# A change to a kernel

A Trainium2 kernel in raw Bass. Each change is traced through the code before it is run; then its result is given, and at the end why.

## The inputs

From the reference program:

~~~python
kernel_name = 'mk_decoder_preln_d2_seqx_r8_7fca3c'
~~~

The reference program's inputs, by name, type and shape:

~~~text
x: float32 [4, 256, 128]
ctx_1024: float32 [4, 256, 128]
mask_BxS2_ik0: int32 [4, 256]
L0_attn_wq: float32 [128, 128]
L0_attn_wk: float32 [128, 128]
L0_attn_wv: float32 [128, 128]
L0_xattn_Wq: float32 [128, 128]
L0_xattn_Wk: float32 [128, 128]
L0_xattn_Wv: float32 [128, 128]
L0_xattn_Wo: float32 [128, 128]
L0_xattn_W_bias: float32 [256, 256]
L0_ffn_w_gate: float32 [8, 128]
L0_ffn_w_in: float32 [8, 512, 128]
L0_ffn_w_out: float32 [8, 128, 512]
L1_attn_Wq: float32 [128, 128]
L1_attn_bq: float32 [128]
L1_attn_Wk: float32 [128, 128]
L1_attn_bk: float32 [128]
L1_attn_Wv: float32 [128, 128]
L1_attn_bv: float32 [128]
L1_attn_Wo: float32 [128, 128]
L1_attn_bo: float32 [128]
L1_xattn_WQ: float32 [128, 128]
L1_xattn_WK: float32 [128, 128]
L1_xattn_WV: float32 [128, 128]
L1_xattn_WO: float32 [128, 128]
L1_ffn_Wg: float32 [4, 128, 4]
L1_ffn_bg: float32 [4, 4]
L1_ffn_W1: float32 [4, 128, 512]
L1_ffn_b1: float32 [4, 512]
L1_ffn_W2: float32 [4, 512, 128]
L1_ffn_b2: float32 [4, 128]
~~~

## The kernel

This version passes the check below. Parts that the changes do not touch are left out, as marked.

~~~python
import concourse.bass as bass
from concourse import mybir
from contextlib import ExitStack
B, T, D = 4, 256, 128
H, DH = 16, 8
P = 128
NT = B * T // P
TPB = T // P
HALF = B * T // 2
HPG = 4
G = H // HPG
QUAD = P // HPG
MAXROW = 3 * DH
E0, F0 = 8, 512
E1, F1, R1 = 4, 512, 4
FC = F1 // P
LN_EPS, Z_EPS = 1e-5, 1e-6
class OwnOrder:
    def __init__(self, engine, semaphore):
        self.engine, self.semaphore, self.base, self.n = engine, semaphore, 0, 0
    def mark(self, instruction):
        instruction.then_inc(self.semaphore, 1)
        self.n += 1
    def wait(self):
        self.engine.wait_ge(self.semaphore, self.base + self.n)
    def step(self, instruction):
        self.mark(instruction)
        self.wait()
# ... lines 29 to 34 left out
def decoder_kernel(nc, w, out):
# ... lines 36 to 39 left out
    with ctx:
        def sb(name, shape, dt=f32):
            return ctx.enter_context(nc.sbuf_tensor(name, shape, dt))
        def sem(name):
            return ctx.enter_context(nc.semaphore(name))
        x = sb("x", [P, NT, D])
        ident = sb("ident", [P, P])
        identb = sb("identb", [P, P], bf16)
# ... lines 48 to 53 stand in the diff
        tie1 = sb("tie1", [P, E1, E1])
        wgate0 = sb("wgate0", [P, E0])
        wi0 = sb("wi0", [P, E0, F0 // P, D])
        wo0 = sb("wo0", [P, E0, F0 // P, D])
        wqkv1 = sb("wqkv1", [P, 3, D])
        bqkv1 = sb("bqkv1", [P, 3, D])
        wo1 = sb("wo1", [P, D])
# ... lines 61 to 70 left out
        v1_tok = sb("v1_tok", [P, NT, D])
# ... lines 72 to 99 left out
        xnT = sb("xnT", [P, B * T])
        big = sb("big", [P, 8192])
        bigr = sb("bigr", [P, 8192], f32r)
        ps = ctx.enter_context(nc.psum_tensor("ps", [P, 8, 512], f32))
# ... lines 104 to 108 left out
        rot2 = tuple(big[:, n:n + 1024].rearrange("p (a n) -> p a n", a=2) for n in (1024, 7168))
        ctx_max = big[:, 6144:6912].rearrange("p (m k d) -> p m k d", m=3, k=TPB)
# ... lines 111 to 114 left out
        km = bigr[:, 4096:8192].rearrange("p (h t) -> p h t", h=H)
        vaug = sb("vaug", [P, TPB, H, QUAD])
        nmax = sb("nmax", [P, TPB, G, P])
        prob = big[:, 0:4096].rearrange("p (s n) -> p s n", s=8)
        oT = big[:, 6144:7168].rearrange("p (g t) -> p g t", g=G)
        gt, eqt = (xn[:, n:n + 4, :].rearrange("p n d -> p (n d)") for n in (0, 4))
        we0 = big[:, 7168:8192].rearrange("p (e d) -> p e d", e=E0)
        ratio = big[:, 4096:5120]
        gate_q = big[:, 0:1024]
# ... lines 124 to 139 stand in the diff
        ghi = bigr[:, 0:4096].rearrange("p (u c n) -> p u c n", u=2, c=FC)
        glo = bigr[:, 4096:8192].rearrange("p (u c n) -> p u c n", u=2, c=FC)
        xhi, xlo = k1hi, k1lo
        oN = sb("oN", [P, TPB, D])
        odif = sb("odif", [P, TPB, D])
        vmean = sb("vmean", [P, B, D])
        mxq = sb("mxq", [P, 2, 2 * TPB, 32])
# ... lines 147 to 159 left out
        S = {}
        def s(name):
            if name not in S:
                S[name] = sem(name)
            return S[name]
        LAYERS = ("at0", "xa0", "ff0", "at1", "xa1", "ff1")
        def ln(L, each):
            return each * LAYERS.index(L)
        block = ctx.enter_context(nc.Block())
        def wait(engine, semaphore, value):
            if not isinstance(value, int) or value > 0:
                engine.wait_ge(semaphore, value)
# ... lines 172 to 176 left out
        def pipelined(engine, step, before_first=None, before_loop=None, beside={}):
# ... lines 178 to 197 left out
        def _(sp):
            def load(name, dst, src):
                sp.dma_start(dst, src).then_inc(s("ld_" + name), 16)
            load("x", x[:, :, :], w["x"].rearrange("(n p) d -> p n d", p=P))
            load("w0", w0[:, :, :], w["w0"])
            load("rope", rope[:, :, :], w["rope"])
            load("sel", sel, w["sel"])
            load("sel", one_row[:, :], w["one_row"])
            load("xa0", wx0[:, :, :], w["wx0"])
            load("xa0", wbiasT[:, :, :], w["wbiasT"])
            load("gate0", wgate0[:, :], w["wgate0"])
            load("gate0", tie0[:, :, :], w["tie0"].partition_broadcast(P))
            load("at1", wqkv1[:, :, :], w["wqkv1"])
            load("at1", bqkv1[:, :, :], w["bqkv1"].partition_broadcast(P))
            load("at1", wo1[:, :], w["wo1"])
            load("at1", bo1[:, :], w["bo1"].partition_broadcast(P))
# ... lines 214 to 219 stand in the diff
            load("xa1", mask_i[:, :], w["mask"])
            load("ff1", wg1[:, :, :], w["wg1"])
            load("ff1", bg1[:, :, :], w["bg1"].partition_broadcast(P))
            load("ff1", b1[:, :, :], w["b1"])
            load("ff1", b2[:, :], w["b2"])
            load("ff1", tie1[:, :, :], w["tie1"].partition_broadcast(P))
            load("ff1", sel_e[:, :, :], w["sel_e"])
            load("ff0", wi0[:, :, :, :], w["wi0"])
            load("ff0", wo0[:, :, :, :], w["wo0"])
            def attention_keys(L):
                def keys(b, g):
# ... lines 231 to 233 left out
                    sp.wait_ge(s(L + "_s"), H * b + HPG * g + HPG)
                    for j in range(HPG):
                        rows = slice(QUAD * j, QUAD * j + QUAD)
# ... lines 237 to 247 left out
            attention_keys("xa1")
            rows = out.rearrange("(n p) d -> p n d", p=P)
            for hf in range(2):
                n = slice(4 * hf, 4 * hf + 4)
                sp.wait_ge(s("final"), hf + 1)
                sp.dma_start(rows[:, n, :], x[:, n, :]).then_inc(s("stored"), 16)
            sp.wait_ge(s("stored"), 32)
        @block.gpsimd
        def _(pool):
            own = OwnOrder(pool, s("pool_own"))
            pool.sem_inc(s("ff1_pad"), 2)
            pool.memset(halfs[:, :], -0.5).then_inc(s("const"), 1)
            pool.memset(mean_w[:, :], 1.0 / T).then_inc(s("const"), 1)
            pool.memset(nmax[:, :, :, :], 0.0).then_inc(s("const"), 1)
            pool.memset(vaug[:, :, :, :], 0.0).then_inc(s("const"), 1)
            pool.memset(km[:, :, :].bitcast(f32), 0.0).then_inc(s("const"), 1)
# ... lines 264 to 281 stand in the diff
                pool.wait_ge(s("at0_rot"), 4 + 2 * (n + 1))
                pool.tensor_tensor(rot1[1][:, a, :], rot1[1][:, a, :], rot2[1][:, a, :], ALU.add).then_inc(s("at0_sum1"), 1)
            pool.wait_ge(s("ctx_mx"), 1)
            for k in range(TPB):
                pool.tensor_tensor(ek[:, k, :, :], ek[:, k, :, :],
                                   ctx_max[:, 2, k:k + 1, :].broadcast_to([P, B, D]), ALU.subtract).then_inc(s("ctx_kd"), 1)
# ... lines 288 to 294 left out
            attention_values("at0", v_tok)
            pool.wait_ge(s("ctx_ek"), 1)
            pool.tensor_tensor(ekv[:, :, :, :], ek[:, :, :, :], ekv[:, :, :, :], ALU.mult).then_inc(s("ctx_ekv"), 1)
            def ratios(hf):
# ... lines 299 to 301 left out
                pool.tensor_tensor(ratio[:, c], ratio[:, c], weights[:, c], ALU.mult).then_inc(s("xa0_rat"), 1)
# ... lines 303 to 307 left out
            def weights_rest(e):
                pool.wait_ge(s("w1_hi"), e + 1)
                pool.tensor_tensor(w1lo[:, e, :], w1f[:, e, :], w1hi[:, e, :].bitcast(f32), ALU.subtract
                                   ).then_inc(s("w1_lo"), 1)
                pool.tensor_tensor(w2lo[:, e, :, :], w2f[:, e, :, :], w2hi[:, e, :, :].bitcast(f32), ALU.subtract
                                   ).then_inc(s("w1_lo"), 1)
            weights_rest(0)
            for n in range(NT):
                pool.wait_ge(s("ff0_pa"), n + 1)
                pool.wait_ge(s("ff0_pd"), n + 1)
                pool.tensor_tensor(prod[:, n % 2, 0:4, :], prod[:, n % 2, 0:4, :], prod[:, n % 2, 4:8, :], ALU.add
# ... lines 319 to 352 stand in the diff
            def round_(r):
                for u in range(2 * E1):
                    U, hf = 2 * E1 * r + u, u // E1
                    c = slice(hf * HALF, hf * HALF + HALF)
                    pool.wait_ge(s("ff1_cmb"), 2 + U + 1)
                    pool.wait_ge(s("ff1_pad"), 2 + U)
                    pool.tensor_tensor(cur[:, c], cur[:, c], yw[:, u % 2, :], ALU.add).then_inc(s("ff1_pad"), 1)
            with pool.Fori(0, R1) as r:
                round_(r)
        @block.scalar
        def _(act):
            for L in ("at0", "xa1"):
# ... lines 365 to 374 left out
            def evacuate_xnT(L, hf, bank=None):
                act.wait_ge(s("ln_xT"), ln(L, 2) + hf + 1)
                act.activation(xnT[:, hf * HALF:hf * HALF + HALF], ps[:, bank or 6 + hf, :], ACT.Copy
                               ).then_inc(s("ln_xnT"), 1)
            def context(tiles):
                for n in tiles:
# ... lines 381 to 384 left out
                    act.activation(v1_tok[:, n, :], ps[:, 4 + n % 2, 2 * D:3 * D], ACT.Copy).then_inc(s("ctx_ev"), 1)
            def stacked_keys(L, b, gg, bank=7):
                act.wait_ge(s(L + "_kstk"), 2 * b + gg + 1)
                for g in (2 * gg, 2 * gg + 1):
                    wait(act, s(L + "_km%d" % g), 16 * HPG * b)
                act.activation(ks[:, 2 * gg:2 * gg + 2, :], ps[:, bank, :].rearrange("p (g t) -> p g t", g=2),
                               ACT.Identity, bias=one_row[:, :]).then_inc(s(L + "_ksev"), 1)
# ... lines 392 to 402 left out
            for hf in range(2):
                act.wait_ge(s("at0_v"), hf + 1)
                act.activation(v_tok[:, 4 * hf:4 * hf + 4, :], ps[:, 6 + hf, :].rearrange("p (n d) -> p n d", d=D),
                               ACT.Copy).then_inc(s("at0_vev"), 1)
# ... lines 407 to 410 left out
            def before_at0_scores():
                rotated(1)
                act.wait_ge(s("ctx_kd"), TPB)
                act.activation(ek[:, :, :, :], ek[:, :, :, :], ACT.Exp).then_inc(s("ctx_ek"), 1)
                act.wait_ge(s("ctx_kd"), TPB + 1)
                act.activation(expbT[:, :, :], expbT[:, :, :], ACT.Exp).then_inc(s("ctx_ek"), 1)
            def evacuate_aft_sums(hf):
                c = slice(hf * HALF, hf * HALF + HALF)
                act.wait_ge(s("xa0_dn"), 2 * hf + 1)
                act.activation(weights[:, c], ps[:, 2 * hf, :], ACT.Copy).then_inc(s("xa0_dne"), 1)
                act.wait_ge(s("xa0_dn"), 2 * hf + 2)
                act.activation(ratio[:, c], ps[:, 2 * hf + 1, :], ACT.Copy, scale=0.5).then_inc(s("xa0_dne"), 1)
            def attention(L, causal):
# ... lines 424 to 427 left out
                def step(k, b, follow):
                    if follow is None and not causal and k == AFT_STEP + 1:
                        evacuate_aft_sums(0)
                    if 7 <= k < H + 7:
                        h = k - 7
                        if there(b):
                            act.wait_ge(s(L + "_s"), H + H * b + h + 1)
                            if h % HPG == 0:
                                act.wait_ge(s(L + "_pv"), G + G * b + h // HPG - 1)
                            c = slice(P if causal else 0, TPB * T)
                            act.activation(prob[:, h % 8, c], ps[:, 2 + h % 2, c], ACT.Exp, scale=DH ** -0.5
                                           ).then_inc(s(L + "_exp"), 1)
                    if k in (5, 7) and there(b):
                        stacked_queries(b, 2 + k // 7)
                    if k in (12, 15) and follow:
                        stacked_queries(b + 1, k // 15)
                    if k in (8, 15) and follow and there(b):
                        stacked_keys(L, b + 1, int(k == 15))
                    if k in (17, 25) and there(b):
                        gg = k // 8 - 2
                        act.wait_ge(s(L + "_pv"), G + G * b + 2 * gg + 2)
                        act.activation(oT[:, 2 * gg:2 * gg + 2, :], ps[:, 4, :].rearrange("p (g t) -> p g t", g=2),
                                       ACT.Copy).then_inc(s(L + "_oT"), 1)
                    if causal and k == 30 and there(b):
                        act.wait_ge(s(L + "_onT"), b + 1)
                        act.activation(oNT[:, :, :], ps[:, 7, 0:TPB * P].rearrange("p (t n) -> p t n", t=TPB),
                                       ACT.Copy).then_inc(s(L + "_onTev"), 1)
# ... lines 455 to 463 left out
            for k in range(2):
                act.wait_ge(s("we_pe"), 4 * (k + 1))
                act.activation(we0[:, 4 * k:4 * k + 4, :], ps[:, 4 + k, :].rearrange("p (e d) -> p e d", d=D),
                               ACT.Copy).then_inc(s("we_ev"), 1)
            for hf in range(2):
                evacuate_xnT("ff0", hf)
            for hf in range(2):
                act.wait_ge(s("ctx_k1"), hf + 1)
                act.activation(k1hi[:, hf * HALF:hf * HALF + HALF], ps[:, 6 + hf, :], ACT.Copy).then_inc(s("ctx_hi"), 1)
# ... lines 473 to 475 left out
            def rounded_weights(experts):
                for e in experts:
                    act.activation(w1hi[:, e, :], w1f[:, e, :], ACT.Copy)
                    act.activation(w2hi[:, e, :, :], w2f[:, e, :, :], ACT.Copy).then_inc(s("w1_hi"), 1)
            act.wait_ge(s("ld_w1"), 32)
            rounded_weights(range(1))
            act.wait_ge(s("ff0_dif"), 1)
            act.activation(dif[:, :], dif[:, :], ACT.Tanh).then_inc(s("ff0_th"), 1)
            act.wait_ge(s("ff0_cw"), 1)
            for n in range(NT):
                act.wait_ge(s("ff0_y"), n + 1)
                if n >= 2:
                    act.wait_ge(s("ff0_red"), n - 1)
                for e in range(E0 // 2):
                    last = act.activation(prod[:, n % 2, e, :], ps[:, 2 * (n % 2), e * D:e * D + D], ACT.Copy,
# ... lines 491 to 520 stand in the diff
                act.wait_ge(s("xa1_q"), hf + 1)
                act.activation(qhi[:, 0, hf * HALF:hf * HALF + HALF], ps[:, hf, :], ACT.Copy).then_inc(s("xa1_hi"), 1)
            attention("xa1", True)
            def spread_weights(U, u):
                act.wait_ge(s("ff1_bcd"), U + 1)
                act.activation(cwb[:, u % 8, :], ps[:, 6, :], ACT.Copy).then_inc(s("ff1_cwb"), 1)
            def gelus(U, u):
                for c in range(FC):
# ... lines 529 to 531 left out
                    act.activation(gel[:, c, :], ps[:, c, :], ACT.Gelu_apprx_tanh,
                                   bias=b1[:, u % E1, c:c + 1]).then_inc(s("ff1_gel"), 1)
# ... lines 534 to 536 left out
            def gate_rows(Hf, hf, bank=7):
                act.wait_ge(s("ff1_ct"), Hf + 1)
                act.activation(cwT[:, hf, :], ps[0:2 * E1, bank, :], ACT.Copy).then_inc(s("ff1_ctev"), 1)
# ... lines 540 to 562 left out
        def _(dve):
            own = OwnOrder(dve, s("dve_own"))
# ... lines 565 to 572 left out
            def ln_stats(L, hf):
                tiles = range(4 * hf, 4 * hf + 4)
                own.wait()
                for n in tiles:
                    own.mark(v.bn_stats(stats[:, n, :], x[:, n, :]))
                own.wait()
                for n in tiles:
                    v.bn_aggr(mv[:, n, :], stats[:, n, :]).then_inc(s("ln_mv"), 1)
            def ln_normalise(L, hf):
                dve.wait_ge(s("ln_rstd"), ln(L, 2) + hf + 1)
                for n in range(4 * hf, 4 * hf + 4):
                    v.tensor_scalar(xn[:, n, :], x[:, n, :], mv[:, n, 0:1], rstd[:, n:n + 1], ALU.subtract, ALU.mult
                                    ).then_inc(s("ln_xn"), 1)
# ... lines 586 to 600 left out
            def rotated_sum(n, a):
                dve.wait_ge(s("at0_rot"), 2 * (n + 1))
                v.tensor_tensor(rot1[0][:, a, :], rot1[0][:, a, :], rot2[0][:, a, :], ALU.add).then_inc(s("at0_sum"), 1)
# ... lines 604 to 620 left out
            def reciprocal_weights(hf):
                c = slice(hf * HALF, hf * HALF + HALF)
                dve.wait_ge(s("xa0_dne"), 2 * hf + 1)
                v.reciprocal(weights[:, c], weights[:, c]).then_inc(s("xa0_rec"), 1)
            def attention(L, causal, next_layer, beside={}):
                def step(k, b, follow):
# ... lines 627 to 635 left out
                    if k < H:
                        dve.wait_ge(s(L + "_mx"), H * b + k + 1)
# ... lines 638 to 647 left out
                    if k in (27, 28):
# ... lines 649 to 651 left out
                        v.reciprocal(rs[:, t, :].unsqueeze(2), o[:, :, DH:DH + 1]).then_inc(s(L + "_rs"), 1)
# ... lines 653 to 655 left out
                        if causal:
# ... lines 657 to 661 left out
                            v.scalar_tensor_tensor(oN[:, t, :], odif[:, t, :], maskf[:, ds(TPB * b + t, 1)],
                                                   oN[:, t, :], ALU.mult, ALU.add).then_inc(s(L + "_on"), 1)
                        else:
                            on.then_inc(s(L + "_on"), 1)
                            dve.wait_ge(s(L + "_on"), 1 + TPB * b + t + 1)
                            xb = x[:, ds(TPB * b + t, 1), :]
                            v.tensor_tensor(xb, xb, oN[:, t:t + 1, :], ALU.add).then_inc(s(L + "_res"), 1)
                    if causal and k == 31:
                        dve.wait_ge(s(L + "_wo"), b + 1)
                        xb = x[:, ds(TPB * b, TPB), :]
# ... lines 672 to 674 left out
                dve.wait_ge(s(L + "_res"), TPB * B + TPB)
# ... lines 676 to 686 left out
            for hf in range(2):
                dve.wait_ge(s("xa0_o"), hf + 1)
                xb = x[:, 4 * hf:4 * hf + 4, :]
# ... lines 690 to 718 left out
            gates_before(ps[:, 4, 0:NT * E0].rearrange("p (n e) -> p n e", e=E0), None, tie0[:, :, :], NT, E0
                         ).then_inc(s("ff0_dif"), 1)
            dve.wait_ge(s("ff0_th"), 1)
            v.scalar_tensor_tensor(cw[:, :], dif[:, :], 1.0, selh[:, :], ALU.add, ALU.mult).then_inc(s("ff0_cw"), 1)
            dve.wait_ge(s("ff0_cw"), 1)
            for n in range(NT + 1):
                if n < NT:
                    dve.wait_ge(s("ff0_y"), n + 1)
                    v.tensor_tensor(prod[:, n % 2, 4:8, :], ps[:, 2 * (n % 2) + 1, :].rearrange("p (e d) -> p e d", d=D),
                                    cw[:, n * E0 + 4:n * E0 + 8].unsqueeze(2).broadcast_to([P, E0 // 2, D]), ALU.mult
                                    ).then_inc(s("ff0_pd"), 1)
                if n >= 1:
                    m = n - 1
                    dve.wait_ge(s("ff0_ps"), m + 1)
                    v.tensor_reduce(yT[:, m * D:m * D + D], prod[:, m % 2, 0:4, :].rearrange("p e d -> p d e"), AX.X, ALU.add
                                    ).then_inc(s("ff0_red"), 1)
                    dve.wait_ge(s("ff0_red"), m + 1)
                    own.mark(v.tensor_tensor(x[:, m, :], x[:, m, :], yT[:, m * D:m * D + D], ALU.add))
                    if m == NT // 2:
                        ln_stats("at1", 0)
            def k1_rest():
                for hf in range(2):
                    c = slice(hf * HALF, hf * HALF + HALF)
                    dve.wait_ge(s("ctx_hi"), hf + 1)
                    v.tensor_tensor(k1lo[:, c], ps[:, 6 + hf, :], k1hi[:, c].bitcast(f32), ALU.subtract
# ... lines 744 to 816 stand in the diff
            dve.wait_ge(s("ld_xa1"), 64)
            dve.wait_ge(s("ld_ff1"), 6 * 16)
            own.mark(v.tensor_copy(sel_er[:, :, :], sel_e[:, :, :]))
            own.mark(v.tensor_scalar(maskf[:, :], mask_i[:, :], 0, None, ALU.not_equal))
            own.wait()
# ... lines 822 to 826 left out
            cur = xnT
            def split_cur(hf):
                c = slice(hf * HALF, hf * HALF + HALF)
                own.step(v.tensor_copy(xhi[:, c], cur[:, c]))
# ... lines 831 to 836 left out
            def first_gates():
                dve.wait_ge(s("ln_xnT"), ln("ff1", 2) + 1)
# ... lines 839 to 859 left out
            def combine(U, u):
# ... lines 861 to 863 left out
                v.scalar_tensor_tensor(yw[:, u % 2, :], ps[:, 4 + u % 2, :], b2[:, u % E1:u % E1 + 1], cwb[:, u, :],
                                       ALU.add, ALU.mult).then_inc(s("ff1_cmb"), 1)
            def add_experts(hf):
                dve.wait_ge(s("fin_T"), hf + 1)
                xb = x[:, 4 * hf:4 * hf + 4, :]
                v.tensor_tensor(xb, xb, ps[:, hf, :].rearrange("p (n d) -> p n d", d=D), ALU.add).then_inc(s("final"), 1)
# ... lines 870 to 895 left out
            dve.wait_ge(s("ln_xnT"), ln("ff1", 2) + 2)
# ... lines 897 to 904 left out
        def _(pe):
            for L in ("at0", "xa1"):
                pe.sem_inc(s(L + "_pv"), G)
                pe.sem_inc(s(L + "_s"), H)
            pe.sem_inc(s("ff1_dn"), 2)
            def transpose_xn(L, hf, bank=None):
                for i in range(4):
                    n = 4 * hf + i
                    pe.wait_ge(s("ln_xn"), ln(L, NT) + n + 1)
                    last = pe.transpose(ps[:, bank or 6 + hf, i * P:i * P + P], xn[:, n, :], ident[:, :])
                last.then_inc(s("ln_xT"), 1)
# ... lines 916 to 921 left out
            def rotary_projections(hf):
                c = slice(hf * HALF, hf * HALF + HALF)
                for n, k in enumerate((2, 3, 0, 1)):
                    if hf:
                        pe.wait_ge(s("at0_rot"), n + 1)
                    pe.matmul(ps[:, k, :], w0[:, k, :], xnT[:, c], start=True, stop=True).then_inc(s("at0_qk"), 1)
# ... lines 928 to 933 left out
            pe.wait_ge(s("ln_xnT"), ln("at0", 2) + 1)
            rotary_projections(0)
            for hf in range(2):
                pe.wait_ge(s("ln_xnT"), ln("at0", 2) + hf + 1)
# ... lines 938 to 957 left out
            def attention(L, causal, k_hi, k_lo, before_first=None, before_loop=None, aft_sums=None,
# ... lines 959 to 963 left out
                def stack_keys(b, g):
                    if g % 2 == 0:
                        pe.wait_ge(s(L + "_ksev"), 2 * b + g // 2 + 1)
                        wait(pe, s(L + "_on"), 1 + TPB * (b - 2 + g // 2))
                        if causal:
                            wait(pe, s(L + "_res"), TPB + TPB * (b - 2 + g // 2))
                    stack(1, b, g, 7, k_hi, k_lo, s(L + "_kstk"))
                def step(k, b, follow):
                    now = there(b)
                    if aft_sums and follow is None and k == AFT_STEP:
                        pe.wait_ge(s(L + "_red"), 2 + H * B)
                        aft_sums(0)
                    if k < H and now:
# ... lines 977 to 981 left out
                        pe.wait_ge(s(L + "_red"), H * b + h + 1)
# ... lines 983 to 990 left out
                    if k in (5, 9, 13, 17) and now:
                        g = (k - 5) // 4
                        pe.wait_ge(s(L + "_red"), 2 + H * b + HPG * g + HPG)
# ... lines 994 to 997 left out
                    if 7 <= k < H + 7 and now:
# ... lines 999 to 1001 left out
                        pe.wait_ge(s(L + "_exp"), H * b + h + 1)
# ... lines 1003 to 1010 left out
                    if 12 <= k < 28 and k % HPG < TPB and now:
                        g, t = (k - 12) // HPG, k % HPG
                        if t == 0:
# ... lines 1014 to 1016 left out
                            pe.wait_ge(s(L + "_exp"), 2 + H * b + HPG * g + HPG)
# ... lines 1018 to 1072 left out
            for hf in range(2):
                transpose_xn("xa0", hf)
                pe.wait_ge(s("ln_xnT"), ln("xa0", 2) + hf + 1)
# ... lines 1076 to 1094 left out
            pe.wait_ge(s("ln_xnT"), ln("ff0", 2) + 2)
            for n in range(NT):
                last = pe.matmul(ps[:, 4, n * E0:n * E0 + E0], xnT[:, n * P:n * P + P], wgate0[:, :], start=True, stop=True)
# ... lines 1098 to 1102 left out
            for b in range(B):
                for k in range(TPB):
                    last = pe.matmul(ps[:, 5, b * D:b * D + D], mean_w[:, :], v1_tok[:, TPB * b + k, :],
                                     start=(k == 0), stop=(k == TPB - 1))
            last.then_inc(s("ctx_vm"), 1)
            for n in range(NT):
                if n >= 2:
                    pe.wait_ge(s("ff0_pa"), n - 1)
                    pe.wait_ge(s("ff0_pd"), n - 1)
                for k in range(2):
# ... lines 1113 to 1180 stand in the diff
            pe.wait_ge(s("xa1_ksev"), 1 + 2)
            for hf in range(2):
                transpose_xn("xa1", hf)
                pe.wait_ge(s("ln_xnT"), ln("xa1", 2) + hf + 1)
                pe.matmul(ps[:, hf, :], wx1[:, 0, :], xnT[:, hf * HALF:hf * HALF + HALF], start=True, stop=True
                          ).then_inc(s("xa1_q"), 1)
            pe.wait_ge(s("xa1_lo"), 1)
            cur = xnT
# ... lines 1189 to 1200 left out
            def first_logits():
                pe.wait_ge(s("ld_ff1"), 6 * 16)
                pe.wait_ge(s("ln_xnT"), ln("ff1", 2) + 1)
# ... lines 1204 to 1271 left out
            pe.wait_ge(s("xa1_res"), TPB + TPB * B)
            pe.wait_ge(s("ln_xnT"), ln("ff1", 2) + 2)
# ... lines 1274 to 1277 left out
def shape_constants():
# ... lines 1279 to 1284 left out
    sign = np.where(np.arange(D) % 2 == 0, -1, 1).astype(f)
    c["rope"] = np.ascontiguousarray(np.stack([np.cos(angle)[:, pair].T, np.sin(angle)[:, pair].T * sign[:, None]], 1)).astype(f)
    sel = np.zeros((P, 2, G, 2, P), f)
    for g in range(G):
        for j in range(HPG):
            for d in range(DH):
                src = (HPG * g + j) * DH + d
                for side, parts in enumerate(((0, 1, 0), (0, 0, 1))):
                    for copy, part in enumerate(parts):
                        sel[src, side, g, part, QUAD * j + DH * copy + d] = 1
    c["sel"] = sel
    c["one_row"] = (np.arange(P) % QUAD == MAXROW).astype(f).reshape(P, 1)
    row, col = np.arange(P)[:, None], np.arange(P)[None, :]
    later_key, earlier_query = np.where(col > row, -1e9, 0), np.where(row > col, -1e9, 0)
    c["tri"] = np.stack([later_key, np.full((P, P), -1e9), earlier_query], 1).astype(np.dtype("bfloat16"))
# ... lines 1300 to 1305 stand in the diff
    for n, E in (("tie0", E0), ("tie1", E1)):
        c[n] = (np.arange(E)[None, :] < np.arange(E)[:, None]).astype(f)
    c["sel_e"] = np.ascontiguousarray(np.broadcast_to(
        (np.arange(2 * E1)[:, None] % E1 == np.arange(E1)[None, :])[:, :, None], (2 * E1, E1, P))).astype(f)
    return c
def laid_out(a):
    import numpy as np
    T_ = lambda m: np.ascontiguousarray(np.asarray(m).T)
    swap = np.arange(D) ^ 1
    w = {
        "x": np.asarray(a["x"]).reshape(B * T, D),
        "ctxT": T_(np.asarray(a["ctx_1024"]).reshape(B * T, D)),
# ... lines 1318 to 1352 left out
~~~

## The check

Each version is built for the chip and then run in the instruction-level simulator with its race detector on. The run must end, and the outputs must be finite and agree with the reference within bounds. A version can fail by a data race, a semaphore race, a deadlock, NaN or inf, wrong values, a read of memory that it has not written, or a refusal by the build. The simulator fills memory that was never written with NaN and refuses most reads of bytes that still belong to an earlier tile.

## Change 1, to the kernel above

~~~diff
--- before.py
+++ after.py
@@ -48,6 +48,8 @@
         trib = sb("trib", [P, TPB + 1, P], bf16)
         one_row = sb("one_row", [P, 1])
         sincos = sb("sincos", [P, TPB, 2])
+        turn = sb("turn", [P, TPB, 2, P])
+        first_row = sb("first_row", [P, P])
         diag = sb("diag", [P, P])
         diag_h = sb("diag_h", [P, H])
         tie0 = sb("tie0", [P, E0, E0])
@@ -124,16 +126,17 @@
         weights = big[:, 5120:6144]
         yT = big[:, 2048:3072]
         prod = big[:, 0:2048].rearrange("p (i e d) -> p i e d", i=2, e=E0)
-        qkv = big[:, 0:1536].rearrange("p (i t c) -> p i t c", i=2, t=TPB)
-        kc = big[:, 1536:2048].rearrange("p (i t c) -> p i t c", i=2, t=TPB)
+        qk1 = big[:, 0:1024].rearrange("p (i t c) -> p i t c", i=2, t=TPB)
+        qk1c = big[:, 1024:2048].rearrange("p (i t c) -> p i t c", i=2, t=TPB)
         rv = big[:, 2048:3080].rearrange("p (i t c) -> p i t c", i=2, t=TPB)
-        qT = big[:, 3080:4104].rearrange("p (i a c) -> p i a c", i=2, a=2)
-        bd = big[:, 4104:4680].rearrange("p (a c) -> p a c", a=2)
-        part = big[:, 4680:4968].rearrange("p (a c) -> p a c", a=2)
-        comb = big[:, 4968:5256].rearrange("p (a c) -> p a c", a=2)
-        att2 = big[:, 5256:5512].rearrange("p (a c) -> p a c", a=2)
-        att = big[:, 5512:5768].rearrange("p (t c) -> p t c", t=TPB)
-        attT = big[:, 5768:6792]
+        qT = big[:, 3080:5128].rearrange("p (i a t z n) -> p i a t z n", i=2, a=2, t=TPB, z=2)
+        bd = big[:, 5128:5704].rearrange("p (a c) -> p a c", a=2)
+        att2 = big[:, 5704:6216].rearrange("p (t a c) -> p t a c", t=TPB, a=2)
+        att = big[:, 6216:6728].rearrange("p (i t c) -> p i t c", i=2, t=TPB)
+        attT = big[:, 6728:7752]
+        den = big[:, 7752:7816].rearrange("p (t a h) -> p t a h", t=TPB, a=2)
+        KV, QT, OUT = 2, 4, 6
+        AT = 2 * (D + H)
         gel = big[:, 0:2048].rearrange("p (s n) -> p s n", s=4)
         cwb = big[:, 2048:6144].rearrange("p (u n) -> p u n", u=8)
         yw = big[:, 6144:7168].rearrange("p (u n) -> p u n", u=2)
@@ -214,6 +217,7 @@
             load("at1", sincos[:, :, :], w["sincos"])
             load("at1", diag[:, :], w["diag"])
             load("at1", diag_h[:, :], w["diag_h"])
+            load("at1", turn[:, :, :, :], w["turn"])
             load("xa1", wx1[:, :, :], w["wx1"])
             load("xa1", trib[:, :, :], w["tri"])
             load("xa1", identb[:, :], w["identb"])
@@ -264,18 +268,22 @@
             pool.wait_ge(s("const"), 5)
             pool.memset(vaug[:, :, :, DH:DH + 1], 1.0).then_inc(s("const"), 1)
             pool.wait_ge(s("const"), 6)
+            pool.memset(first_row[:, :], 0.0).then_inc(s("at1_row"), 1)
+            pool.wait_ge(s("at1_row"), 1)
+            pool.memset(first_row[0:1, :], 1.0).then_inc(s("at1_row"), 1)
             def rstds(L, hf):
                 n = slice(4 * hf, 4 * hf + 4)
                 pool.wait_ge(s("ln_mv"), ln(L, NT) + 4 * hf + 4)
                 own.step(pool.tensor_scalar(vare[:, n], mv[:, n, 1], LN_EPS, None, ALU.add))
                 pool.tensor_tensor(rstd[:, n], vare[:, n], halfs[:, n], ALU.pow).then_inc(s("ln_rstd"), 1)
-            def attention_values(L, vals):
-                with pool.Fori(0, B) as b:
+            def attention_values(L, vals, after=lambda b: None):
+                for b in range(B):
                     for g in range(G):
                         pool.wait_ge(s(L + "_pv"), G * b + g + 1)
                         pool.tensor_copy(vaug[:, :, HPG * g:HPG * g + HPG, 0:DH],
                                          vals[:, ds(TPB * b, TPB), HPG * DH * g:HPG * DH * (g + 1)]
                                          .rearrange("p k (h d) -> p k h d", d=DH)).then_inc(s(L + "_vaug"), 1)
+                    after(b)
             for hf in range(2):
                 rstds("at0", hf)
             for n, a in enumerate((1, 0)):
@@ -319,34 +327,15 @@
                                    ).then_inc(s("ff0_ps"), 1)
             for hf in range(2):
                 rstds("at1", hf)
-            pool.wait_ge(s("ld_at1"), 7 * 16)
+            pool.wait_ge(s("ld_at1"), 8 * 16)
             for i in range(2):
-                pool.tensor_copy(rv[:, i, :, 2 * D:2 * D + 2], sincos[:, :, :])
+                pool.tensor_copy(rv[:, i, :, 2 * D:2 * D + 2], sincos[:, :, :]).then_inc(s("at1_rvc"), 1)
             pool.wait_ge(s("ln_xn"), ln("at1", NT) + NT)
             pool.tensor_tensor(x[:, :, :], x[:, :, :], bo1[:, :].unsqueeze(1).broadcast_to([P, NT, D]), ALU.add
                                ).then_inc(s("at1_bo"), 1)
-            def values(b):
-                i = b % 2
-                pool.wait_ge(s("at1_qe"), TPB * (b + 1))
-                if b >= 2:
-                    pool.wait_ge(s("at1_kv"), b - 1)
-                for t in range(TPB):
-                    for a in range(2):
-                        last = pool.tensor_scalar(rv[:, i, t, a * D:a * D + D], qkv[:, i, t, 2 * D:3 * D],
-                                                  sincos[:, t, a:a + 1], None, ALU.mult)
-                last.then_inc(s("at1_rv"), 1)
-            values(0)
-            for b in range(B):
-                pool.wait_ge(s("at1_nrm"), b + 1)
-                pool.tensor_scalar(kc[:, b % 2, :, :], qkv[:, b % 2, :, D:2 * D], -1.0, 1.0, ALU.mult, ALU.add
-                                   ).then_inc(s("at1_kc"), 1)
-                if b + 1 < B:
-                    values(b + 1)
-            for e in range(1, E1):
-                weights_rest(e)
             for hf in range(2):
                 rstds("xa1", hf)
-            attention_values("xa1", v1_tok)
+            attention_values("xa1", v1_tok, lambda b: weights_rest(b + 1) if b + 1 < E1 else None)
             for hf in range(2):
                 rstds("ff1", hf)
             cur = xnT
@@ -491,30 +480,61 @@
                                           scale=cw[:, n * E0 + e:n * E0 + e + 1])
                 last.then_inc(s("ff0_pa"), 1)
             rounded_weights(range(1, E1))
-            for hf in range(2):
-                evacuate_xnT("at1", hf)
+            def turned_values(b):
+                if b >= 2:
+                    act.wait_ge(s("at1_kv"), 2 * (b - 1))
+                act.wait_ge(s("at1_v"), b + 1)
+                for t in range(TPB):
+                    for z in range(2):
+                        last = act.activation(rv[:, b % 2, t, z * D:z * D + D], ps[:, 1, t * D:t * D + D], ACT.Copy,
+                                              scale=sincos[:, t, z:z + 1])
+                last.then_inc(s("at1_rv"), 1)
             def exponentials(b):
                 act.wait_ge(s("at1_sub"), b + 1)
-                act.activation(qkv[:, b % 2, :, 0:2 * D], qkv[:, b % 2, :, 0:2 * D], ACT.Exp).then_inc(s("at1_ex"), 1)
-            def queries(b):
-                act.wait_ge(s("at1_qT"), b + 1)
+                act.activation(qk1[:, b % 2, :, :], qk1[:, b % 2, :, :], ACT.Exp).then_inc(s("at1_ex"), 1)
+            def complements(b):
+                act.wait_ge(s("at1_nrm"), b + 1)
                 if b >= 2:
-                    act.wait_ge(s("at1_out"), TPB * (b - 1))
-                act.activation(qT[:, b % 2, 0, :], ps[:, 6, 0:T], ACT.Copy)
-                act.activation(qT[:, b % 2, 1, :], ps[:, 6, 0:T], ACT.Copy, scale=-1.0, bias=1.0).then_inc(s("at1_qTe"), 1)
+                    act.wait_ge(s("at1_kv"), 2 * (b - 1))
+                act.activation(qk1c[:, b % 2, :, :], qk1[:, b % 2, :, :], ACT.Copy, scale=-1.0, bias=1.0
+                               ).then_inc(s("at1_cmp"), 1)
+            def queries(b, a):
+                act.wait_ge(s("at1_qT"), 2 * b + a + 1)
+                if b >= 2:
+                    act.wait_ge(s("at1_out"), b - 1)
+                act.activation(qT[:, b % 2, a, :, :, :], ps[:, QT + a, :].rearrange("p (t z n) -> p t z n", t=TPB, z=2),
+                               ACT.Copy).then_inc(s("at1_qTe"), 1)
             def result(b):
                 act.wait_ge(s("at1_aT"), b + 1)
-                act.activation(attT.rearrange("p (l b) -> p b l", b=B)[:, b, :], ps[:, 7, 0:T], ACT.Copy
-                               ).then_inc(s("at1_aTe"), 1)
+                act.activation(attT.rearrange("p (t l b) -> p b t l", t=TPB, b=B)[:, b, :, :], ps[:, OUT:OUT + TPB, AT:AT + P],
+                               ACT.Copy).then_inc(s("at1_aTe"), 1)
+            act.wait_ge(s("ld_at1"), 8 * 16)
+            evacuate_xnT("at1", 0, QT)
+            turned_values(0)
+            evacuate_xnT("at1", 1, QT + 1)
             exponentials(0)
+            turned_values(1)
+            complements(0)
+            queries(0, 0)
             exponentials(1)
-            queries(0)
-            for b in range(B):
-                if b + 2 < B:
-                    exponentials(b + 2)
-                if b + 1 < B:
-                    queries(b + 1)
-                result(b)
+            queries(0, 1)
+            complements(1)
+            turned_values(2)
+            queries(1, 0)
+            exponentials(2)
+            queries(1, 1)
+            result(0)
+            turned_values(3)
+            complements(2)
+            queries(2, 0)
+            exponentials(3)
+            queries(2, 1)
+            result(1)
+            complements(3)
+            queries(3, 0)
+            queries(3, 1)
+            result(2)
+            result(3)
             first_stacked_keys("xa1")
             for hf in range(2):
                 evacuate_xnT("xa1", hf)
@@ -744,73 +764,74 @@
                                     ).then_inc(s("ctx_lo"), 1)
             ln_stats("at1", 1)
             ln_normalise("at1", 0)
+            ln_normalise("at1", 1)
             k1_rest()
-            ln_normalise("at1", 1)
-            dve.wait_ge(s("ld_at1"), 7 * 16)
+            dve.wait_ge(s("ld_at1"), 8 * 16)
             def project(b):
                 i = b % 2
-                for t in range(TPB):
-                    n = TPB * b + t
-                    dve.wait_ge(s("at1_qkv"), n + 1)
-                    v.tensor_tensor(qkv[:, i, t, :], ps[:, n % 2, 0:3 * D], bqkv1[:, :, :].rearrange("p a d -> p (a d)"),
-                                    ALU.add).then_inc(s("at1_qe"), 1)
-                dve.wait_ge(s("at1_qe"), TPB * (b + 1))
-                heads = qkv[:, i, :, 0:2 * D].rearrange("p t (g d) -> p t g d", d=DH)
+                dve.wait_ge(s("at1_qk"), b + 1)
+                if b >= 2:
+                    dve.wait_ge(s("at1_kv"), 2 * (b - 1))
+                heads = ps[:, 0, :].rearrange("p (t g d) -> p t g d", t=TPB, d=DH)
                 own.step(v.tensor_reduce(mxq[:, i, 0:TPB, :], heads, AX.X, ALU.max))
-                v.tensor_tensor(heads, heads, mxq[:, i, 0:TPB, :].unsqueeze(3).broadcast_to([P, TPB, 2 * H, DH]),
+                v.tensor_tensor(qk1[:, i, :, :].rearrange("p t (g d) -> p t g d", d=DH), heads,
+                                mxq[:, i, 0:TPB, :].unsqueeze(3).broadcast_to([P, TPB, 2 * H, DH]),
                                 ALU.subtract).then_inc(s("at1_sub"), 1)
             def normalise(b):
                 i = b % 2
                 dve.wait_ge(s("at1_ex"), b + 1)
-                heads = qkv[:, i, :, 0:2 * D].rearrange("p t (g d) -> p t g d", d=DH)
+                heads = qk1[:, i, :, :].rearrange("p t (g d) -> p t g d", d=DH)
                 sums = sumq[:, i, 0:TPB, :]
                 own.step(v.tensor_reduce(sums, heads, AX.X, ALU.add))
                 own.step(v.reciprocal(sums, sums))
                 v.tensor_tensor(heads, heads, sums.unsqueeze(3).broadcast_to([P, TPB, 2 * H, DH]), ALU.mult
                                 ).then_inc(s("at1_nrm"), 1)
             def blocks(b):
-                dve.wait_ge(s("at1_kv"), b + 1)
                 if b >= 1:
-                    dve.wait_ge(s("at1_out"), TPB * b)
+                    dve.wait_ge(s("at1_out"), b)
                 for a in range(2):
+                    dve.wait_ge(s("at1_kv"), 2 * b + a + 1)
                     halves = bd[:, a, :].rearrange("p (z c) -> p z c", z=2)
-                    v.tensor_tensor(halves[:, :, 0:D], ps[:, 4 + a, 0:2 * D].rearrange("p (z c) -> p z c", z=2),
+                    v.tensor_tensor(halves[:, :, 0:D], ps[:, KV + a, 0:2 * D].rearrange("p (z c) -> p z c", z=2),
                                     diag[:, :].unsqueeze(1).broadcast_to([P, 2, D]), ALU.mult)
                     last = v.tensor_tensor(halves[:, :, D:D + H],
-                                           ps[:, 4 + a, 2 * D:2 * D + 2].unsqueeze(2).broadcast_to([P, 2, H]),
+                                           ps[:, KV + a, 2 * D:2 * D + 2].unsqueeze(2).broadcast_to([P, 2, H]),
                                            diag_h[:, :].unsqueeze(1).broadcast_to([P, 2, H]), ALU.mult)
                 last.then_inc(s("at1_bd"), 1)
             def outputs(b):
+                dve.wait_ge(s("at1_out"), b + 1)
+                if b >= 2:
+                    dve.wait_ge(s("at1_aT"), b - 1)
+                both = ps[:, OUT:OUT + TPB, 0:AT].rearrange("p t (a c) -> p t a c", a=2)
+                own.step(v.tensor_scalar(den[:, :, :, :], both[:, :, :, D:D + H], Z_EPS, None, ALU.max))
+                own.step(v.reciprocal(den[:, :, :, :], den[:, :, :, :]))
                 for t in range(TPB):
-                    dve.wait_ge(s("at1_out"), TPB * b + t + 1)
-                    if b >= 1 and t == 0:
-                        dve.wait_ge(s("at1_aT"), b)
-                    own.step(v.tensor_scalar(part[:, :, :], ps[:, 2:4, 0:D + H], sincos[:, t, 0:1], None, ALU.mult))
-                    v.scalar_tensor_tensor(comb[:, :, :], ps[:, 2:4, D + H:2 * (D + H)], sincos[:, t, 1:2],
-                                           part[:, :, :], ALU.mult, ALU.add).then_inc(s("at1_comb"), 1)
-                    dve.wait_ge(s("at1_comb"), TPB * b + t + 1)
-                    z = comb[:, :, D:D + H]
-                    own.step(v.tensor_scalar(z, z, Z_EPS, None, ALU.max))
-                    own.step(v.reciprocal(z, z))
-                    own.step(v.tensor_tensor(att2[:, :, :].rearrange("p a (h d) -> p a h d", d=DH),
-                                             comb[:, :, 0:D].rearrange("p a (h d) -> p a h d", d=DH),
-                                             z.unsqueeze(3).broadcast_to([P, 2, H, DH]), ALU.mult))
-                    v.tensor_tensor(att[:, t, :], att2[:, 0, :], att2[:, 1, :], ALU.add).then_inc(s("at1_att"), 1)
+                    own.mark(v.tensor_tensor(att2[:, t, :, :].rearrange("p a (h d) -> p a h d", d=DH),
+                                             both[:, t, :, 0:D].rearrange("p a (h d) -> p a h d", d=DH),
+                                             den[:, t, :, :].unsqueeze(3).broadcast_to([P, 2, H, DH]), ALU.mult))
+                own.wait()
+                v.tensor_tensor(att[:, b % 2, :, :], att2[:, :, 0, :], att2[:, :, 1, :], ALU.add).then_inc(s("at1_att"), 1)
             project(0)
+            normalise(0)
             project(1)
-            normalise(0)
-            for b in range(B):
-                if b + 1 < B:
-                    normalise(b + 1)
-                blocks(b)
-                if b + 2 < B:
-                    project(b + 2)
-                outputs(b)
+            normalise(1)
+            blocks(0)
+            project(2)
+            outputs(0)
+            normalise(2)
+            blocks(1)
+            project(3)
+            outputs(1)
+            normalise(3)
+            blocks(2)
+            outputs(2)
+            blocks(3)
+            outputs(3)
             dve.wait_ge(s("at1_bo"), 1)
             for hf in range(2):
                 dve.wait_ge(s("at1_wo"), hf + 1)
                 xb = x[:, 4 * hf:4 * hf + 4, :]
-                own.mark(v.tensor_tensor(xb, xb, ps[:, hf, :].rearrange("p (n d) -> p n d", d=D), ALU.add))
+                own.mark(v.tensor_tensor(xb, xb, ps[:, KV + hf, :].rearrange("p (n d) -> p n d", d=D), ALU.add))
                 ln_stats("xa1", hf)
             for hf in range(2):
                 ln_normalise("xa1", hf)
@@ -1113,68 +1134,102 @@
                     last = pe.matmul(ps[:, 2 * (n % 2) + k, :], xnT[:, n * P:n * P + P], we0[:, 4 * k:4 * k + 4, :],
                                      start=True, stop=True)
                 last.then_inc(s("ff0_y"), 1)
-            pe.wait_ge(s("ctx_lo"), 2)
             pe.wait_ge(s("ctx_vme"), 1)
-            pe.wait_ge(s("ld_at1"), 7 * 16)
-            transpose_xn("at1", 0)
+            pe.wait_ge(s("ff0_dif"), 1)
+            pe.wait_ge(s("ld_at1"), 8 * 16)
+            pe.wait_ge(s("at1_row"), 2)
+            transpose_xn("at1", 0, QT)
             def qkv_tiles(b):
+                if b == 0:
+                    pe.wait_ge(s("ff0_pa"), NT)
+                    pe.wait_ge(s("ff0_pd"), NT)
+                else:
+                    pe.wait_ge(s("at1_sub"), b)
+                    pe.wait_ge(s("at1_rv"), b)
+                pe.wait_ge(s("ln_xnT"), ln("at1", 2) + TPB * b // 4 + 1)
+                pe.matmul(ps[:, 0, :].rearrange("p (t c) -> p t c", t=TPB), first_row[:, :],
+                          bqkv1[:, 0:2, :].rearrange("p a d -> p (a d)").unsqueeze(1).broadcast_to([P, TPB, 2 * D]),
+                          start=True, stop=False)
                 for t in range(TPB):
                     n = TPB * b + t
-                    pe.wait_ge(s("ln_xnT"), ln("at1", 2) + n // 4 + 1)
-                    if n >= 2:
-                        pe.wait_ge(s("at1_qe"), n - 1)
-                    pe.matmul(ps[:, n % 2, 0:3 * D], xnT[:, n * P:n * P + P], wqkv1[:, :, :], start=True, stop=True
-                              ).then_inc(s("at1_qkv"), 1)
-            def keys_values(b):
-                i = b % 2
-                pe.wait_ge(s("at1_nrm"), b + 1)
-                if b >= 1:
-                    pe.wait_ge(s("at1_qTe"), b)
+                    last = pe.matmul(ps[:, 0, t * 2 * D:(t + 1) * 2 * D], xnT[:, n * P:n * P + P], wqkv1[:, 0:2, :],
+                                     start=False, stop=(t == TPB - 1))
+                last.then_inc(s("at1_qk"), 1)
+                pe.matmul(ps[:, 1, 0:TPB * D].rearrange("p (t c) -> p t c", t=TPB), first_row[:, :],
+                          bqkv1[:, 2, :].unsqueeze(1).broadcast_to([P, TPB, D]), start=True, stop=False)
+                for t in range(TPB):
+                    n = TPB * b + t
+                    last = pe.matmul(ps[:, 1, t * D:t * D + D], xnT[:, n * P:n * P + P], wqkv1[:, 2, :],
+                                     start=False, stop=(t == TPB - 1))
+                last.then_inc(s("at1_v"), 1)
+            def turned_queries(b, a):
+                if b == 0:
+                    pe.wait_ge(s("ln_xnT"), ln("at1", 2) + 2)
                 else:
-                    pe.wait_ge(s("ln_xnT"), ln("at1", 2) + 2)
+                    pe.wait_ge(s("at1_qTe"), 2 * b + a - 1)
+                rows = (qk1, qk1c)[a]
                 for t in range(TPB):
-                    last = pe.transpose(ps[:, 6, t * P:t * P + P], qkv[:, i, t, 0:D], ident[:, :])
+                    last = pe.matmul(ps[:, QT + a, t * 2 * P:(t + 1) * 2 * P], rows[:, b % 2, t, 0:D], turn[:, t, :, :],
+                                     start=True, stop=True)
                 last.then_inc(s("at1_qT"), 1)
-                pe.wait_ge(s("at1_rv"), b + 1)
-                pe.wait_ge(s("at1_kc"), b + 1)
+            def keys_values(b, a):
                 if b >= 1:
                     pe.wait_ge(s("at1_bd"), b)
-                for a in range(2):
-                    for t in range(TPB):
-                        keys = (qkv[:, i, t, D:2 * D], kc[:, i, t, :])[a]
-                        last = pe.matmul(ps[:, 4 + a, 0:2 * D + 2], keys, rv[:, i, t, :],
-                                         start=(t == 0), stop=(t == TPB - 1))
+                rows = (qk1, qk1c)[a]
+                for t in range(TPB):
+                    last = pe.matmul(ps[:, KV + a, 0:2 * D + 2], rows[:, b % 2, t, D:2 * D], rv[:, b % 2, t, :],
+                                     start=(t == 0), stop=(t == TPB - 1))
                 last.then_inc(s("at1_kv"), 1)
-            qkv_tiles(0)
-            transpose_xn("at1", 1)
-            qkv_tiles(1)
-            keys_values(0)
-            for b in range(B):
-                i = b % 2
-                if b + 2 < B:
-                    qkv_tiles(b + 2)
+            def plain_side(b):
+                pe.wait_ge(s("at1_nrm"), b + 1)
+                turned_queries(b, 0)
+                pe.wait_ge(s("at1_rv"), b + 1)
+                keys_values(b, 0)
+            def complement_side(b):
+                pe.wait_ge(s("at1_cmp"), b + 1)
+                turned_queries(b, 1)
+                keys_values(b, 1)
+            def attend(b):
                 pe.wait_ge(s("at1_bd"), b + 1)
-                pe.wait_ge(s("at1_qTe"), b + 1)
-                for t in range(TPB):
-                    if TPB * b + t >= 1:
-                        pe.wait_ge(s("at1_comb"), TPB * b + t)
-                    for a in range(2):
-                        last = pe.matmul(ps[:, 2 + a, 0:2 * (D + H)], qT[:, i, a, t * P:t * P + P], bd[:, a, :],
-                                         start=True, stop=True)
-                    last.then_inc(s("at1_out"), 1)
-                    if t == 0 and b + 1 < B:
-                        keys_values(b + 1)
-                pe.wait_ge(s("at1_att"), TPB * (b + 1))
+                pe.wait_ge(s("at1_qTe"), 2 * b + 2)
                 if b >= 1:
                     pe.wait_ge(s("at1_aTe"), b)
+                else:
+                    pe.wait_ge(s("ctx_lo"), 2)
                 for t in range(TPB):
-                    last = pe.transpose(ps[:, 7, t * P:t * P + P], att[:, t, :], ident[:, :])
+                    for a in range(2):
+                        for z in range(2):
+                            last = pe.matmul(ps[:, OUT + t, a * (D + H):(a + 1) * (D + H)], qT[:, b % 2, a, t, z, :],
+                                             bd[:, a, z * (D + H):(z + 1) * (D + H)], start=(z == 0), stop=(z == 1))
+                last.then_inc(s("at1_out"), 1)
+            def feature_rows(b):
+                pe.wait_ge(s("at1_att"), b + 1)
+                for t in range(TPB):
+                    last = pe.transpose(ps[:, OUT + t, AT:AT + P], att[:, b % 2, t, :], ident[:, :])
                 last.then_inc(s("at1_aT"), 1)
+            qkv_tiles(0)
+            transpose_xn("at1", 1, QT + 1)
+            qkv_tiles(1)
+            pe.wait_ge(s("at1_rvc"), 2)
+            plain_side(0)
+            complement_side(0)
+            for b in range(1, B):
+                if b + 1 < B:
+                    qkv_tiles(b + 1)
+                if b >= 2:
+                    feature_rows(b - 2)
+                plain_side(b)
+                attend(b - 1)
+                complement_side(b)
+            feature_rows(B - 2)
+            attend(B - 1)
+            feature_rows(B - 1)
             pe.wait_ge(s("at1_aTe"), B)
             for hf in range(2):
                 for n in range(4):
                     r = 4 * hf + n
-                    last = pe.matmul(ps[:, hf, n * D:n * D + D], attT[:, r * P:r * P + P], wo1[:, :], start=True, stop=True)
+                    last = pe.matmul(ps[:, KV + hf, n * D:n * D + D], attT[:, r * P:r * P + P], wo1[:, :],
+                                     start=True, stop=True)
                 last.then_inc(s("at1_wo"), 1)
             stack_first_keys("xa1", k1hi[:, :], k1lo[:, :])
             pe.wait_ge(s("ld_xa1"), 64)
@@ -1300,6 +1355,7 @@
     c["identb"] = np.eye(P, dtype=np.dtype("bfloat16"))
     idx = (f(np.pi / 2) * np.arange(1, T + 1, dtype=f) / f(T)).astype(f)
     c["sincos"] = np.ascontiguousarray(np.stack([np.sin(idx), np.cos(idx)], 1).reshape(TPB, P, 2).transpose(1, 0, 2)).astype(f)
+    c["turn"] = np.ascontiguousarray(np.eye(P, dtype=f)[:, None, None, :] * c["sincos"][:, :, :, None]).astype(f)
     head = np.arange(D) // DH
     c["diag"] = (head[:, None] == head[None, :]).astype(f)
     c["diag_h"] = (head[:, None] == np.arange(H)[None, :]).astype(f)
~~~

### Trace

1. The diff in order.
- SBUF: `turn` [P,2,2,128] and `first_row` [P,128] are added.
- `big` is re-cut: `qk1` 0:1024, `qk1c` 1024:2048, `rv` 2048:3080, `qT` 3080:5128, `bd` 5128:5704, `att2` 5704:6216, `att` 6216:6728, `attT` 6728:7752, `den` 7752:7816. PSUM: KV banks 2,3; QT 4,5; OUT 6,7; AT = 288.
- sync: an eighth `at1` load.
- gpsimd: `first_row` memsets (`at1_row`); `attention_values` unrolled with `after`; `at1_rvc`; `values`/`kc` removed; `weights_rest(1..3)` moved into xa1.
- scalar: turned values, exponentials, complements, queries, results in a hand order.
- vector: `project`, `normalise`, `blocks`, `outputs` reordered; `ln_normalise("at1", 1)` before `k1_rest`.
- tensor: bias by matmul, turned queries, split keys/values, `attend`, `feature_rows`; `wo` into banks 2,3.
- Constants: `turn`.

2. Space and sizes. `turn` is 2048 B and `first_row` 512 B, so growth is 2560 B per partition. The full total needs omitted declarations and cannot be formed. The `big` cuts check: `rv` 2·2·258 = 1032, `qT` 2·2·2·2·128 = 2048, `bd` 2·288 = 576, `den` 2·2·16 = 64. They touch without overlapping, ending at 7816 < 8192.

3. Loads. The `at1` loads are wqkv1, bqkv1, wo1, bo1, sincos, diag, diag_h, turn: 8·16 = 128. Each printed wait is `8 * 16`, the full total, so no partial count is trusted.

4. `first_row`. The zero memset increments to 1, `pool.wait_ge(s("at1_row"), 1)` orders the second memset, and PE waits for 2. Row 0 is ones, so `first_row.T @ bqkv1` is bqkv1[0,n] in every row, which is the bias.

5. Does the bias survive accumulation? Bank 0: the bias matmul has start=True over 512 columns; then t=0 and t=1 with start=False add to 0:256 and 256:512. Bank 1 does likewise over 256 columns. Columns 0:256 of bank 0 never see stop=True; the Trainium skill's PSUM page states that `last_mm` has no observable effect, and the written bits are set by the first matmul. The sums are right.

6. Banks on entry. Bank 4 held the gate logits, and PE waits `ff0_dif`; besides, PE saw `ff0_pa` at 6, which ACT reached after `ff0_cw`. Bank 5 held the means, with `ctx_vme` waited. Banks 0..3 are released by `ff0_pa` and `ff0_pd` at NT = 8. Banks 6,7 are read by `k1_rest`; `attend(0)` waits `ctx_lo` 2. The removed early `ctx_lo` wait guarded those banks only in the printed lines, and the xnT transposes now use 4 and 5.

7. `big` on entry. ACT writes `rv(0)` over `yT`. DVE's `ln_stats("at1", 1)` has `own.wait()` after every x add, then normalise, transpose, evacuation, `qkv_tiles(0)`, `at1_v`: ordered. Pool's columns 2304, 2562, 2820, 3078 follow `rstds("at1",1)`, behind the same wait. `qk1` over `prod`: DVE has passed `ff0_ps` 8 and `ff0_red` 8. `attT` and `den` over `we0`: the ff0 matmuls ended before `ff0_y` 8. Omitted aliases above 6792 cannot be checked.

8. Reuse of banks 0 and 1. `qkv_tiles(b)` waits `at1_sub` b and `at1_rv` b, the last readers of each. The xnT waits give 1,1,2,2 for b=0..3, matching tiles 0-3 and 4-7.

9. Rings of two. `project(2)` writes `qk1[0]` after `at1_kv` 2. Does ACT's `complements(0)` still read it? `at1_kv` 2 comes from `complement_side(0)`, behind `at1_cmp` 1, so no. `turned_values(3)` waits kv 4, the end of batch 1. `complements(2)` waits kv 2, and PE completes matmuls in program order, so turned queries are done too. `queries(2, a)` waits `at1_out` 1, and `queries(3, a)` waits 2.

10. QT banks. `turned_queries(b,a)` waits `at1_qTe` 2b+a-1: b=1 gives 1 and 2, b=3 gives 5 and 6, exactly `queries(b-1,a)`. At b=0 `ln_xnT` +2 covers both evacuations. `turn` is diag(sin or cos), so the result is q[n,d]·sincos[n].

11. KV banks. `keys_values(b,a)` waits `at1_bd` b. `blocks` waits kv 2b+1 for bank 2 while PE may fill bank 3: different banks. It overwrites `bd` after `at1_out` b. Each (b,a) group starts at t=0 and ends at t=1. The sin/cos columns are ready by `at1_rvc` 2.

12. OUT banks. Per t, group a=0 completes z=0,1 before a=1's start clears the bank's bits; a finished group loses nothing. The transpose to 288:416 waits `at1_att`, after DVE's reads. `attend(b)` waits `at1_aTe` b, which follows DVE and ACT reads of batch b-1. Two engines never read these banks together: `result(b)` ends before `attend(b+1)`.

13. `outputs`. `den` passes through two `own.step`s; the `att2` products are marked and awaited before the add. `att[b%2]` waits `at1_aT` b-1 for b ≥ 2. Each multiply takes one PSUM input and one SBUF input. The product sums sin and cos first, clamps each side, then adds sides, as before.

14. Could the hand orders lock? PE qkv0 gives DVE sub1 and ACT rv1; E0, N0, C0 follow, then plain and complement 0 give kv2. P1, E1, N1 give nrm2; B0 gives bd1; PE qkv2, plain1, attend0, complement1 give out1, kv4. ACT: TV2, Q10, E2 (after P2), Q11, then R0. R0 needs aT1, which needs att1 from O0, already possible at out1; PE reaches `feature_rows(0)` after qkv3 (sub3, rv3), both earlier than R0. Next B1 gives bd2, plain2 waits for qTe3, attend1 for aTe1, complement2 for cmp3.

15. The tail. O1 gives att2, N3 nrm4, B2 bd3. PE: feature1, plain3 (qTe5, rv4), attend2 (qTe6, aTe2 from R1), complement3 (cmp4 from C3). Q30 and Q31 need out2 only. O2 gives att3, B3 bd4, feature2 aT3, R2 aTe3, then attend3, O3, feature3, R3. No cycle.

16. `wo` and after. Banks 2,3 were last read by `blocks(3)`, covered by `at1_bd` 4. The result copy keeps the index t·512+l·4+b of the old `(l b)` layout. Banks 0,1 for xa1 queries were freed by sub4 and rv4. Banks 6,7 are freed by `at1_aTe` 4.

17. Pool. Unrolled waits use the same values as the loop. `weights_rest(1..3)` runs after batches 0..2 of xa1, and `w1_hi` 4 is raised earlier on ACT. Whether `w1f` aliases something written in xa1 stands in omitted lines. `bo1` is added after `ln_xn` of all eight tiles, and DVE waits `at1_bo`.

18. Weighing. No step ends in a fault. The riskiest new access is the `qk1` overwrite in `project(2)` beside ACT's complement read, closed by `dve.wait_ge(s("at1_kv"), 2 * (b - 1))` through `at1_cmp`. Remaining risk lies in omitted aliases, the unformed space total, and the unclosed stop flag. The forecast is a pass.

Verdict before the run: it passes the check (chance of passing: 82 in 100).

### Result

The version passed the check. It also gave the right result on a Trainium2 chip.

## Why change 1 passed

A near version failed with a data race:

~~~text
PsumBankConflict: PSUM bank conflict (core 0): DVE READ(ps) and the earlier Activation READ(ps) both use PSUM bank 0, partitions 0-31, and nothing orders them: the earlier instruction is Activation instruction #192 and engine DVE is only synchronized with Activation instructions through #190.
Prior Instruction I-869 : ACT Activation out=[dt.float32@big_set+2176:[[8192, 128], [1, 128]]] in=[dt.float32@ps_set+256:[[4096, 128], [1, 128]], 0, dt.float32@sincos_set+1:[[4, 128], [1, 1]], 0] func=ActivationFunctionType.Copy 
[cut]
~~~

From that version to this one:

~~~diff
--- before.py
+++ after.py
@@ -484,8 +484,8 @@
                 if b >= 2:
                     act.wait_ge(s("at1_kv"), 2 * (b - 1))
+                act.wait_ge(s("at1_v"), b + 1)
                 for t in range(TPB):
-                    act.wait_ge(s("at1_qkv"), TPB * b + t + 1)
                     for z in range(2):
-                        last = act.activation(rv[:, b % 2, t, z * D:z * D + D], ps[:, t, 2 * D:3 * D], ACT.Copy,
+                        last = act.activation(rv[:, b % 2, t, z * D:z * D + D], ps[:, 1, t * D:t * D + D], ACT.Copy,
                                               scale=sincos[:, t, z:z + 1])
                 last.then_inc(s("at1_rv"), 1)
@@ -770,8 +770,8 @@
             def project(b):
                 i = b % 2
-                dve.wait_ge(s("at1_qkv"), TPB * (b + 1))
+                dve.wait_ge(s("at1_qk"), b + 1)
                 if b >= 2:
                     dve.wait_ge(s("at1_kv"), 2 * (b - 1))
-                heads = ps[:, 0:TPB, 0:2 * D].rearrange("p t (g d) -> p t g d", d=DH)
+                heads = ps[:, 0, :].rearrange("p (t g d) -> p t g d", t=TPB, d=DH)
                 own.step(v.tensor_reduce(mxq[:, i, 0:TPB, :], heads, AX.X, ALU.max))
                 v.tensor_tensor(qk1[:, i, :, :].rearrange("p t (g d) -> p t g d", d=DH), heads,
@@ -1147,10 +1147,20 @@
                     pe.wait_ge(s("at1_sub"), b)
                     pe.wait_ge(s("at1_rv"), b)
+                pe.wait_ge(s("ln_xnT"), ln("at1", 2) + TPB * b // 4 + 1)
+                pe.matmul(ps[:, 0, :].rearrange("p (t c) -> p t c", t=TPB), first_row[:, :],
+                          bqkv1[:, 0:2, :].rearrange("p a d -> p (a d)").unsqueeze(1).broadcast_to([P, TPB, 2 * D]),
+                          start=True, stop=False)
                 for t in range(TPB):
                     n = TPB * b + t
-                    pe.wait_ge(s("ln_xnT"), ln("at1", 2) + n // 4 + 1)
-                    pe.matmul(ps[:, t, 0:3 * D], xnT[:, n * P:n * P + P], wqkv1[:, :, :], start=True, stop=False)
-                    pe.matmul(ps[:, t, 0:3 * D], first_row[:, :], bqkv1[:, :, :], start=False, stop=True
-                              ).then_inc(s("at1_qkv"), 1)
+                    last = pe.matmul(ps[:, 0, t * 2 * D:(t + 1) * 2 * D], xnT[:, n * P:n * P + P], wqkv1[:, 0:2, :],
+                                     start=False, stop=(t == TPB - 1))
+                last.then_inc(s("at1_qk"), 1)
+                pe.matmul(ps[:, 1, 0:TPB * D].rearrange("p (t c) -> p t c", t=TPB), first_row[:, :],
+                          bqkv1[:, 2, :].unsqueeze(1).broadcast_to([P, TPB, D]), start=True, stop=False)
+                for t in range(TPB):
+                    n = TPB * b + t
+                    last = pe.matmul(ps[:, 1, t * D:t * D + D], xnT[:, n * P:n * P + P], wqkv1[:, 2, :],
+                                     start=False, stop=(t == TPB - 1))
+                last.then_inc(s("at1_v"), 1)
             def turned_queries(b, a):
                 if b == 0:
~~~

The easiest place to break was the split of the QKV projection between two readers. DVE takes queries and keys in `project`, while ACT takes values in `turned_values`, and nothing orders one after the other.

The passing version gives each reader its own bank. DVE reads `ps[:, 0, :]` after `at1_qk`, and ACT reads `ps[:, 1, t * D:t * D + D]` after `at1_v`. PE refills either bank only after `pe.wait_ge(s("at1_sub"), b)` and `pe.wait_ge(s("at1_rv"), b)`.

The near version kept q, k and v of tile t together in bank t. ACT read `ps[:, t, 2 * D:3 * D]` and DVE read `ps[:, 0:TPB, 0:2 * D]`, both released by `at1_qkv`.

The message's ACT instruction reads at `ps_set+256`, writes at `big_set+2176` and scales by `sincos_set+1`, so it is t=0, z=1 of an even batch. The gap between #190 and #192 fits b=0, where only one evacuation of xnT and the z=0 copy stand before it. The DVE read is likely the `tensor_reduce` of `project(0)`, since the message does not name it. Their columns were disjoint, but the bank and partitions 0-31 were shared.

The deciding rule stands in both the message and the Trainium skill's PSUM page: two engines must not access one bank and quadrant unordered, read against read included. The page reports the error and wrong read data on trn2. The near version on a chip: not run.

The trace in hindsight. The forecast was right. One clause is false: step 15 says that Q30 and Q31 need out2 only, but `queries` also waits for `at1_qT`, here 7 and 8. PE raises these in `plain_side(3)` and `complement_side(3)`, so no deadlock follows. Step 8 came nearest to the deciding place: it names `at1_sub` and `at1_rv` as the releases of banks 0 and 1. It checks only PE's refill against the readers, and never says that DVE stays in bank 0 and ACT in bank 1. Step 12 asks the two-reader question, but only for the OUT banks. Step 18 named the `qk1` overwrite as riskiest, a different place from the near failure. Steps 2, 7 and 17 left the space total and the aliases in omitted lines open. The pass and the right chip result settle the space fit and show no harm from those aliases or from the missing stop flag of step 5 in these runs.

To carry over. When one PSUM result is split between two reading engines, list the banks and quadrants each engine reads and require separate banks, separate quadrants or a wait between the readers. Disjoint columns of one bank, or a shared wait on the producing matmul, do not order the two reads.
